# A change to a kernel

A Trainium2 kernel in Tile for eight cores. Each change is traced through the code before it is run; then its result is given, and at the end why.

## The inputs

From the reference program:

~~~python
kernel_name = 'mk_audio_tower_d2_tok_audfeat512_r4_1dc763'
~~~

The reference program's inputs, by name, type and shape, before any split over the cores:

~~~text
x: bfloat16 [64, 256, 64]
L0_tok_weight: bfloat16 [128, 192]
L0_tok_bias: bfloat16 [1, 128]
L0_attn_W_v: bfloat16 [128, 128]
L0_attn_W_theta: bfloat16 [128, 128]
L0_ffn_Wq: bfloat16 [1024, 128]
L0_ffn_bq: bfloat16 [1024]
L0_ffn_keys: bfloat16 [8, 2, 128, 64]
L0_ffn_w_down_embed: bfloat16 [16384, 128]
L0_ffn_w_up_embed: bfloat16 [16384, 128]
L1_attn_Wq: bfloat16 [128, 512]
L1_attn_Wk: bfloat16 [128, 512]
L1_attn_Wv: bfloat16 [128, 512]
L1_attn_Wo: bfloat16 [512, 128]
L1_attn_bo: bfloat16 [128]
L1_ffn_attn_w: bfloat16 [128, 1]
L1_ffn_attn_b: bfloat16 [1]
L1_ffn_gate_w: bfloat16 [128, 8]
L1_ffn_gate_b: bfloat16 [8]
L1_ffn_w1: bfloat16 [8, 128, 512]
L1_ffn_b1: bfloat16 [8, 512]
L1_ffn_w2: bfloat16 [8, 512, 128]
L1_ffn_b2: bfloat16 [8, 128]
~~~

## The kernel

This version passes the check below. Parts that the changes do not touch are left out, as marked.

~~~python
import numpy as np
import ml_dtypes
import concourse.bass as bass
import concourse.tile as tile
from concourse import mybir
BF = mybir.dt.bfloat16
F32 = mybir.dt.float32
I32 = mybir.dt.int32
U32 = mybir.dt.uint32
ALU = mybir.AluOpType
ACTF = mybir.ActivationFunctionType
AX = mybir.AxisListType
PSUM = bass.MemoryType.PSUM
DRAM = bass.MemoryType.DRAM
B, S, D = 8, 85, 128
N = B * S
HALF = 4 * S
def input_shard_spec():
    return {"x": (("core_a", "core_b", "hbm"), None, None)}
class K:
    def __init__(self, tc, ins, outs):
        self.tc, self.nc, self.ins, self.outs = tc, tc.nc, ins, outs
    def const(self, arr, dt, name):
        nc = self.nc
        t = self.wp.tile(list(arr.shape), dt, name=name)
        src = nc.inline_tensor(arr, name="c_" + name)
        nc.scalar.dma_start(out=t[:], in_=src[tuple(slice(None) for _ in arr.shape)])
# ... lines 28 to 30 left out
    def bankpair(self):
        return self.psX.tile([128, 2, 512], F32, name="px2")
    def bank(self, dt=F32):
        return self.psM.tile([128, 512 if dt == F32 else 1024], dt, name="pm")
    def bankc(self, dt=F32):
        return self.psC.tile([128, 512 if dt == F32 else 1024], dt, name="pc")
    def layernorm(self, h, out, lo, hi):
        nc = self.nc
        n = hi - lo
        hb = self.lp.tile([128, HALF], BF, name="ln_hb")
        nc.scalar.copy(hb[:, 0:n], h[:, lo:hi])
        ps = self.bankpair()
        mp, vp = ps[:, 0, 0:n], ps[:, 1, 0:n]
        nc.tensor.matmul(mp, self.onesd[:], hb[:, 0:n], start=True, stop=True)
        xc = self.lp.tile([128, HALF], F32, name="ln_xc")
        nc.vector.tensor_tensor(out=xc[:, 0:n], in0=h[:, lo:hi], in1=mp, op=ALU.subtract)
        yield
        nc.scalar.activation(out=hb[:, 0:n], in_=xc[:, 0:n], func=ACTF.Square)
        nc.tensor.matmul(vp, self.onesd[:], hb[:, 0:n], start=True, stop=True)
        rs = self.lp.tile([128, HALF], F32, name="ln_rs")
        yield
        nc.scalar.activation(out=rs[:, 0:n], in_=vp, func=ACTF.Ln, bias=self.eps[:])
        nc.scalar.activation(out=rs[:, 0:n], in_=rs[:, 0:n], func=ACTF.Exp, scale=-0.5)
        nc.vector.tensor_tensor(out=out[:, lo:hi], in0=xc[:, 0:n], in1=rs[:, 0:n], op=ALU.mult)
    def run(self):
        tc, nc, ins = self.tc, self.nc, self.ins
        from contextlib import ExitStack
        with ExitStack() as es:
            P = lambda **k: es.enter_context(tc.tile_pool(**k))
            T = dict(reuse_waits="tile")
            self.wp = P(name="w", bufs=1)
            self.psX = P(name="psX", bufs=2, space=PSUM)
            self.psM = P(name="psM", bufs=2, space=PSUM)
            self.psC = P(name="psC", bufs=2, space=PSUM)
            self.dp = P(name="dram", bufs=1, space=DRAM)
            self.lp = P(name="lnp", bufs=2, **T)
            self.ip = P(name="gidx", bufs=1, **T)
            self.gp = P(name="g", bufs=4, **T)
            self.gt2 = P(name="g2", bufs=2, **T)
            with ExitStack() as ds:
                D = lambda **k: ds.enter_context(tc.tile_pool(**k))
                self.pw = D(name="pw", bufs=1, **T)
                self.sp = D(name="ps", bufs=2, **T)
                with (tc.tile_pool(name="fw", bufs=1, **T) as self.fw, tc.tile_pool(name="fs", bufs=2, **T) as self.fs,
                      tc.tile_pool(name="wdn", bufs=4, **T) as self.wdp, tc.tile_pool(name="il", bufs=3, **T) as self.ilp):
                    self.setup()
                    self.front_weights()
                    for _ in zip(self.front(0), self.front(1)):
                        pass
                    self.peer_weights()
                    self.build_tables()
                self.gxp = D(name="gx", bufs=2, **T)
                self.op = D(name="oh", bufs=2, **T)
# ... lines 84 to 102 stand in the diff
        self.pin()
        self.xt = [self.fw.tile([S, 4, 192], BF, name="xt%d" % k) for k in range(2)]
        for k in (1, 0):
            nc.sync.dma_start(out=self.xt[k][:], in_=ins["x"][4 * k:4 * k + 4, 0:255, :].rearrange("b (n t) d -> n b (t d)", t=3))
        self.tw = self.fw.tile([128, 192], BF, name="tw")
        nc.scalar.dma_start(out=self.tw[:], in_=ins["L0_tok_weight"][:, :])
        self.identb = self.const(np.eye(128).astype(bf), BF, "identb")
        self.wv0 = self.fw.tile([128, 2, 128], BF, name="wv0")
        nc.scalar.dma_start(out=self.wv0[:, 0, :], in_=ins["L0_attn_W_theta"][:, :])
        nc.scalar.dma_start(out=self.wv0[:, 1, :], in_=ins["L0_attn_W_v"][:, :])
        self.tb = self.fw.tile([1, 128], BF, name="tb")
        nc.scalar.dma_start(out=self.tb[:], in_=ins["L0_tok_bias"][:, :])
        self.onesd = wp.tile([128, 128], BF, name="onesd")
        nc.vector.memset(self.onesd[:], 1.0 / 128)
        self.ones = wp.tile([128, HALF], BF, name="ones")
        nc.vector.memset(self.ones[:], 1.0)
        self.eps = wp.tile([128, 1], F32, name="eps")
# ... lines 120 to 126 left out
        self.codes = wp.tile([128, 128], I32, name="codes")
        nc.gpsimd.iota(self.codes[:], [[1, 128]], base=0, channel_multiplier=0)
        self.identf = self.const(np.eye(128).astype(np.float32), F32, "identf")
        self.wdn, self.wu = [], self.pw.tile([128, 128, 128], BF, name="wu")
        wd = ins["L0_ffn_w_down_embed"].rearrange("(i j) d -> i j d", j=128)
        wu = ins["L0_ffn_w_up_embed"].rearrange("(i j) d -> i j d", j=128)
        for c in range(8):
            js = slice(c * 16, c * 16 + 16)
            nc.sync.dma_start(out=self.wu[:, js, :], in_=wu[:, js, :])
            t = self.wdp.tile([128, 16, 128], BF, name="wdn")
            nc.sync.dma_start(out=t[:], in_=wd[:, js, :])
            self.wdn.append(t)
        self.table = self.dp.tile([16384, 256], BF, name="table")
        self.iota = self.pw.tile([128, 128, CP], BF, name="iota")
        nc.gpsimd.iota(self.iota[:], [[1, 128], [0, CP]], base=0, channel_multiplier=0, allow_small_or_imprecise_dtypes=True)
    def load_back(self):
        nc, ins, wp = self.nc, self.ins, self.bw
        bf = ml_dtypes.bfloat16
        def row(name, n, src):
            t = wp.tile([1, n], BF, name=name)
            nc.sync.dma_start(out=t[:], in_=src)
# ... lines 148 to 150 left out
        for k in "qkv":
            t = wp.tile([128, 512], BF, name="aw" + k)
            nc.sync.dma_start(out=t[:], in_=ins["L1_attn_W" + k][:, :])
            self.aw.append(t)
        self.awo = wp.tile([128, 4, 128], BF, name="awo")
        nc.sync.dma_start(out=self.awo[:], in_=ins["L1_attn_Wo"].rearrange("(c p) o -> p c o", p=128))
        self.wp, keep = wp, self.wp
        self.mask = self.const(np.triu(np.ones((S, S))).astype(bf), BF, "mask")
# ... lines 159 to 162 left out
        self.wp = keep
# ... lines 164 to 166 left out
        self.fgb = row("fgb", 8, one(ins["L1_ffn_gate_b"]))
        self.fgw = wp.tile([128, 8], BF, name="fgw")
        nc.sync.dma_start(out=self.fgw[:], in_=ins["L1_ffn_gate_w"][:, :])
        bb = wp.tile([40, 128], BF, name="bb")
        nc.sync.dma_start(out=bb[0:32, :], in_=ins["L1_ffn_b1"].rearrange("e (c p) -> (e c) p", p=128))
        nc.sync.dma_start(out=bb[32:40, :], in_=ins["L1_ffn_b2"][:, :])
        self.w1 = wp.tile([128, 8, 512], BF, name="w1")
        nc.sync.dma_start(out=self.w1[:], in_=ins["L1_ffn_w1"].rearrange("e d h -> d e h"))
        self.w2 = wp.tile([128, 32, 128], BF, name="w2")
        nc.sync.dma_start(out=self.w2[:], in_=ins["L1_ffn_w2"].rearrange("e (c p) o -> p (e c) o", p=128))
        pt = self.bank(BF)
        nc.tensor.transpose(pt[:, 0:40], bb[:], self.identb[0:40, 0:40])
        self.b12 = wp.tile([128, 40], F32, name="b12")
        nc.vector.tensor_copy(out=self.b12[:], in_=pt[:, 0:40])
        pa = self.bank()
        nc.tensor.matmul(pa[:, 0:128], self.faw[:], self.ones[0:1, 0:128], start=True, stop=True)
        self.awb = wp.tile([128, 128], BF, name="awb")
# ... lines 184 to 199 stand in the diff
        self.wt2 = self.fw.tile([64, 128], BF, name="wt2")
        self.wtv = self.fw.tile([128, 256], BF, name="wtv")
        pt = self.bank(BF)
        nc.tensor.transpose(pt[:, 0:128], self.tw[:, 0:128], self.identb[:])
        nc.tensor.transpose(pt[0:64, 128:256], self.tw[:, 128:192], self.identb[:])
        nc.tensor.transpose(pt[:, 256:384], self.wv0[:, 0, :], self.identb[:])
        nc.tensor.transpose(pt[:, 384:512], self.wv0[:, 1, :], self.identb[:])
        nc.vector.tensor_copy(out=self.wt1[:], in_=pt[:, 0:128])
        nc.vector.tensor_copy(out=self.wt2[:], in_=pt[0:64, 128:256])
        nc.scalar.copy(self.wtv[:], pt[:, 256:512])
        self.h = self.wp.tile([128, N], F32, name="h")
        self.q = self.wp.tile([128, N], BF, name="q")
# ... lines 212 to 214 left out
    def front(self, hf):
        nc, sp = self.nc, self.fs
        h, q, xn = self.h, self.q, self.xn0
        lo, hi = hf * HALF, hf * HALF + HALF
        p1, p2 = self.bank(BF), self.bankc(BF)
        for j in range(4):
            nc.tensor.transpose(p1[:, j * 86:j * 86 + S], self.xt[hf][:, j, 0:128], self.identb[0:S, 0:S])
            nc.tensor.transpose(p2[0:64, j * 86:j * 86 + S], self.xt[hf][:, j, 128:192], self.identb[0:S, 0:S])
        yield
# ... lines 224 to 226 left out
        nc.scalar.copy(s2[:], p2[0:64, 0:344].rearrange("p (b n) -> p b n", b=4)[:, :, 0:S])
        ph = self.bank()
        nc.tensor.matmul(ph[:, 0:HALF], self.wt1[:], s1[:].rearrange("p b n -> p (b n)"), start=True, stop=False)
        nc.tensor.matmul(ph[:, 0:HALF], self.wt2[:], s2[:].rearrange("p b n -> p (b n)"), start=False, stop=False)
        nc.tensor.matmul(ph[:, 0:HALF], self.tb[:], self.ones[0:1, 0:HALF], start=False, stop=True)
        nc.vector.tensor_copy(out=h[:, lo:hi], in_=ph[:, 0:HALF])
        yield
        for _ in self.layernorm(h, xn, lo, hi):
            yield
        tv = sp.tile([S, 4, 256], BF, name="tv")
        pv = self.bankpair()
        for j in range(4):
            b = hf * 4 + j
            nc.tensor.matmul(pv[0:S, j // 2, (j % 2) * 256:(j % 2) * 256 + 256], xn[:, b * S:b * S + S], self.wtv[:], start=True, stop=True)
        nc.scalar.copy(tv[:, 0:2, :], pv[0:S, 0, :].rearrange("p (a b) -> p a b", a=2))
        nc.vector.tensor_copy(out=tv[:, 2:4, :], in_=pv[0:S, 1, :].rearrange("p (a b) -> p a b", a=2))
        yield
        pk = self.bank()
# ... lines 245 to 248 left out
        po = self.bankc()
        for j in range(4):
            b = hf * 4 + j
            o = po[:, j * S:j * S + S]
            nc.tensor.matmul(o, tv[:, j, 128:256], self.onesS[:], start=True, stop=False)
            nc.tensor.matmul(o, kv[:, j, :], xn[:, b * S:b * S + S], start=False, stop=True)
        nc.vector.tensor_tensor(out=h[:, lo:hi], in0=h[:, lo:hi], in1=po[:, 0:HALF], op=ALU.add)
        yield
        for _ in self.layernorm(h, q, lo, hi):
            yield
        yield
    def peer_weights(self):
        nc, wp = self.nc, self.wp
        kt = self.fw.tile([128, 8, 128], BF, name="kt")
        pt = self.bankc(BF)
        for hh in range(8):
            nc.tensor.transpose(pt[:, hh * 128:(hh + 1) * 128], self.keys[:, 2 * hh:2 * hh + 2, :].rearrange("e c f -> e (c f)"), self.identb[:])
        nc.vector.tensor_copy(out=kt[:], in_=pt[:].rearrange("p (a b) -> p a b", a=8))
        pb = self.bank(BF)
# ... lines 268 to 271 left out
        bias = self.pw.tile([1, 8, 2, 128], BF, name="bias")
        for g in range(2):
            pm = self.bankpair()
            for j in range(4):
                hh = g * 4 + j
                for c in range(2):
                    pr = slice(c * 64, c * 64 + 64)
                    nc.tensor.matmul(pm[:, c, j * 128:(j + 1) * 128], self.pwq[pr, hh, :], kt[pr, hh, :], start=True, stop=True)
            src = pm[:].rearrange("p c (a b) -> p a c b", a=4)
            nc.scalar.copy(M[:, g * 4:g * 4 + 4, 0, :], src[:, :, 0, :])
            nc.vector.tensor_copy(out=M[:, g * 4:g * 4 + 4, 1, :], in_=src[:, :, 1, :])
        for g in range(2):
            pm = self.bankpair()
            for j in range(4):
                hh = g * 4 + j
                for c in range(2):
                    pr = slice(c * 64, c * 64 + 64)
                    nc.tensor.matmul(pm[0:1, c, j * 128:(j + 1) * 128], bq[pr, hh:hh + 1], kt[pr, hh, :], start=True, stop=True)
            nc.scalar.copy(bias[:, g * 4:g * 4 + 4, :, :], pm[0:1].rearrange("p c (a b) -> p a c b", a=4))
        self.M, self.bias = M, bias
    def build_tables(self):
# ... lines 293 to 295 left out
        for c in range(8):
            js = slice(c * 16, c * 16 + 16)
            il = self.ilp.tile([128, 16, 2, 128], BF, name="il")
            nc.vector.tensor_copy(out=il[:, :, 0, :], in_=self.wdn[c][:])
            nc.vector.tensor_copy(out=il[:, :, 1, :], in_=self.wu[:, js, :])
            nc.gpsimd.dma_start(out=tv[:, js, :, :], in_=il[:])
            for k in range(2):
                pt = self.bankc(BF)
                for j in range(8):
                    nc.tensor.transpose(pt[:, j * 128:(j + 1) * 128], self.wdn[c][:, k * 8 + j, :], self.identb[:])
                dst = self.wdT[:, c * 16 + k * 8:c * 16 + k * 8 + 8, :]
                nc.scalar.copy(dst, pt[:].rearrange("p (a b) -> p a b", b=128))
    def route(self, n0, T, ex):
        nc, sp = self.nc, self.sp
        Mf = self.M[:].rearrange("d h c e -> d (h c e)")
        bf = self.bias[:].rearrange("d h c e -> d (h c e)")
        v = sp.tile([128, 8, 2, 8], F32, name="v16")
        for j in range(4):
            ps = self.bank()
            nc.tensor.matmul(ps[0:T, :], self.q[:, n0:n0 + T], Mf[:, j * 512:(j + 1) * 512], start=True, stop=False)
            nc.tensor.matmul(ps[0:T, :], self.ones[0:1, 0:T], bf[:, j * 512:(j + 1) * 512], start=False, stop=True)
            sc = sp.tile([128, 4, 128], I32, name="sc")
            nc.vector.scalar_tensor_tensor(out=sc[0:T], in0=ps[0:T, :].bitcast(I32).rearrange("p (a b) -> p a b", a=4), scalar=-128, in1=self.codes[0:T].unsqueeze(1).to_broadcast([T, 4, 128]), op0=ALU.bitwise_and, op1=ALU.bitwise_or)
            for g in range(4):
                nc.vector.max(out=v[0:T, j * 2 + g // 2, g % 2, :], in_=sc[0:T, g, :].bitcast(F32))
        c1 = sp.tile([128, 8, 8], I32, name="c1")
        c2 = sp.tile([128, 8, 8], I32, name="c2")
        nc.vector.tensor_scalar(out=c1[0:T], in0=v[0:T, :, 0, :].bitcast(I32), scalar1=127, scalar2=7, op0=ALU.bitwise_and, op1=ALU.logical_shift_left)
        nc.vector.tensor_scalar(out=c2[0:T], in0=v[0:T, :, 1, :].bitcast(I32), scalar1=127, scalar2=None, op0=ALU.bitwise_and)
        sm = sp.tile([128, 8, 20], F32, name="sm")
        cc = sp.tile([128, 8, 20], I32, name="cc")
        for (a0, na, nb, o) in ((0, 1, 8, 0), (1, 1, 4, 8), (2, 2, 2, 12), (4, 4, 1, 16)):
            shp = [T, 8, na, nb]
            def bc(ap_a, ap_b):
                return ap_a.unsqueeze(3).to_broadcast(shp), ap_b.unsqueeze(2).to_broadcast(shp)
            if na == 1:
                A = lambda t: t.to_broadcast([T, 8, nb])
                sa, sb = v[0:T, :, 0, a0:a0 + 1].to_broadcast([T, 8, nb]), v[0:T, :, 1, 0:nb]
                ca, cb = c1[0:T, :, a0:a0 + 1].to_broadcast([T, 8, nb]), c2[0:T, :, 0:nb]
                so, co = sm[0:T, :, o:o + nb], cc[0:T, :, o:o + nb]
            elif nb == 1:
                sa, sb = v[0:T, :, 0, a0:a0 + na], v[0:T, :, 1, 0:1].to_broadcast([T, 8, na])
                ca, cb = c1[0:T, :, a0:a0 + na], c2[0:T, :, 0:1].to_broadcast([T, 8, na])
                so, co = sm[0:T, :, o:o + na], cc[0:T, :, o:o + na]
            else:
                sa, sb = bc(v[0:T, :, 0, a0:a0 + na], v[0:T, :, 1, 0:nb])
                ca, cb = bc(c1[0:T, :, a0:a0 + na], c2[0:T, :, 0:nb])
                so = sm[0:T, :, o:o + 4].rearrange("p h (a b) -> p h a b", a=na)
                co = cc[0:T, :, o:o + 4].rearrange("p h (a b) -> p h a b", a=na)
            nc.vector.tensor_tensor(out=so, in0=sa, in1=sb, op=ALU.add)
# ... lines 346 to 350 left out
        code = self.ip.tile([128, 8, 8], I32, name="code%d" % n0)
        nc.vector.tensor_scalar(out=code[0:T], in0=top[0:T].bitcast(I32), scalar1=16383, scalar2=None, op0=ALU.bitwise_and)
        nc.vector.tensor_scalar(out=top[0:T].bitcast(I32), in0=top[0:T].bitcast(I32), scalar1=-16384, scalar2=8192, op0=ALU.bitwise_and, op1=ALU.bitwise_or)
        nc.vector.tensor_tensor(out=ex[0:T], in0=top[0:T], in1=top[0:T, :, 0:1].to_broadcast([T, 8, 8]), op=ALU.subtract)
# ... lines 355 to 360 left out
    def softmax(self, ex):
        nc = self.nc
        nc.scalar.activation(out=ex[:], in_=ex[:], func=ACTF.Exp)
        es = self.sp.tile([128, 3, 8], F32, name="es")
        nc.vector.tensor_reduce(out=es[:], in_=ex[:], axis=AX.X, op=ALU.add)
        nc.vector.reciprocal(out=es[:], in_=es[:])
        wt = self.sp.tile([128, 3, 64], BF, name="wt")
        nc.vector.tensor_tensor(out=wt[:].rearrange("p r (h k) -> p r h k", h=8), in0=ex[:], in1=es[:].unsqueeze(3).to_broadcast([128, 3, 8, 8]), op=ALU.mult)
        return wt
    def gather_idx(self, n0, T, code):
        nc, sp = self.nc, self.sp
        P = T // 2
        cw = sp.tile([128, 64], F32, name="cw")
        nc.vector.tensor_copy(out=cw[0:T, :].rearrange("p (h k) -> p h k", h=8), in_=code[0:T])
        pt = self.bank()
        nc.tensor.transpose(pt[0:64, 0:T], cw[0:T, :], self.identf[0:T, 0:T])
        idx = self.ip.tile([128, 64], U32, name="idx%d" % n0)
        pv = pt[0:64, 0:T].rearrange("p (a t) -> p a t", t=2)
        for t in range(2):
            nc.vector.tensor_copy(out=idx[t * 64:t * 64 + 64, 0:P], in_=pv[:, :, t])
        return idx
    def gather_wm(self, n0, T, wt, idx):
        nc, sp = self.nc, self.sp
        P = T // 2
        wm = self.ip.tile([128, 64, 2], BF, name="wm%d" % n0)
        nc.vector.memset(wm[:], 0.0)
        pt = self.bank(BF)
        nc.tensor.transpose(pt[0:64, 0:T], wt[0:T, :], self.identb[0:T, 0:T])
        pv = pt[0:64, 0:T].rearrange("p (a t) -> p a t", t=2)
        for t in range(2):
            nc.vector.tensor_copy(out=wm[t * 64:t * 64 + 64, 0:P, t], in_=pv[:, :, t])
        return [(n0 + 2 * c0, min(CH, P - c0), idx, wm, c0) for c0 in range(0, P, CH)]
    def gather_chunk(self, n0, n, idx, wm, c0):
        nc = self.nc
        g = self.gp.tile([128, CH, 256], BF, name="g")
        for j in range(n):
            nc.gpsimd.indirect_dma_start(out=g[:, j, :], out_offset=None, in_=self.table[:, :], in_offset=bass.IndirectOffsetOnAxis(ap=idx[:, c0 + j:c0 + j + 1], axis=0))
        pg = self.bankc(BF)
        for j in range(n):
# ... lines 400 to 405 stand in the diff
            nc.tensor.matmul(px[:, 2 * j:2 * j + 2], gt[:, j, :], self.q[:, n0 + 2 * j:n0 + 2 * j + 2], start=True, stop=True)
        ge = self.gt2.tile([128, 2 * CH], BF, name="ge")
        if self.in_back:
            x = self.gt2.tile([128, 2 * CH], F32, name="gex")
            u = self.gt2.tile([128, 2 * CH], F32, name="geu")
            x, u = x[:, 0:2 * n], u[:, 0:2 * n]
            nc.vector.tensor_copy(out=x, in_=px)
            nc.vector.tensor_tensor(out=u, in0=x, in1=x, op=ALU.mult)
            nc.vector.tensor_scalar(out=u, in0=u, scalar1=0.044715, scalar2=1.0, op0=ALU.mult, op1=ALU.add)
            nc.vector.tensor_tensor(out=u, in0=u, in1=x, op=ALU.mult)
            nc.scalar.activation(out=u, in_=u, func=ACTF.Exp, scale=-2.0 * float(np.sqrt(2.0 / np.pi)))
            nc.vector.tensor_scalar(out=u, in0=u, scalar1=1.0, scalar2=None, op0=ALU.add)
            nc.vector.reciprocal(out=u, in_=u)
            nc.vector.tensor_tensor(out=ge[:, 0:2 * n], in0=u, in1=x, op=ALU.mult)
        else:
# ... lines 421 to 426 stand in the diff
        nc.vector.tensor_tensor(out=hv, in0=hv, in1=po, op=ALU.add)
    def dense_ij(self, n0, T, code):
        nc, sp = self.nc, self.sp
        P = T // 2
        ij = sp.tile([128, 2, 64], I32, name="ij")
        cf = code[0:T].rearrange("p h k -> p (h k)")
        nc.vector.tensor_scalar(out=ij[0:T, 0, :], in0=cf, scalar1=7, scalar2=None, op0=ALU.logical_shift_right)
        nc.vector.tensor_scalar(out=ij[0:T, 1, :], in0=cf, scalar1=127, scalar2=None, op0=ALU.bitwise_and)
        cw = sp.tile([128, 2, 64], BF, name="cwb")
        nc.vector.tensor_copy(out=cw[0:T], in_=ij[0:T])
        pt = self.bank(BF)
        nc.tensor.transpose(pt[:, 0:T], cw[0:T].rearrange("p a b -> p (a b)"), self.identb[0:T, 0:T])
        ijw = self.ip.tile([128, 3, 64], BF, name="ijw%d" % n0)
        for k in range(2):
            pv = pt[k * 64:k * 64 + 64, 0:T].rearrange("p (a t) -> p a t", t=2)
            for t in range(2):
                nc.vector.tensor_copy(out=ijw[t * 64:t * 64 + 64, k, 0:P], in_=pv[:, :, t])
        return ijw
    def dense_w(self, T, wt, ijw):
        nc = self.nc
        P = T // 2
        pt = self.bank(BF)
        nc.tensor.transpose(pt[0:64, 0:T], wt[0:T, :], self.identb[0:T, 0:T])
        pv = pt[0:64, 0:T].rearrange("p (a t) -> p a t", t=2)
        for t in range(2):
            nc.vector.tensor_copy(out=ijw[t * 64:t * 64 + 64, 2, 0:P], in_=pv[:, :, t])
    def dense_x(self, n0, T, gx):
        nc = self.nc
        for j0 in range(0, 128, 8):
            ps = self.bankpair()
            for j in range(8):
# ... lines 458 to 511 stand in the diff
                next(xg[k], None)
        exg, exd = self.soft("g"), self.soft("d")
        idx = []
        for k, t in enumerate(GT):
            code = self.route(*t, exg[:, k])
            idx.append(self.gather_idx(*t, code))
            xs(0, 5)
        wt = self.softmax(exg)
# ... lines 520 to 542 stand in the diff
        lo, hi = b0 * S, b1 * S
        n, nb = hi - lo, b1 - b0
        self.flush(hi)
        xn = self.xn1
        self.pin()
        for _ in self.layernorm(self.h, xn, lo, hi):
            pass
        yield 3.0
        ek = self.sp.tile([128, 4, HALF], BF, name="ek")
        at = self.sp.tile([128, 4, HALF], BF, name="at")
        for c2 in range(2):
            pk = self.bankpair()
            for a in range(2):
# ... lines 556 to 564 stand in the diff
        nc.tensor.matmul(po[:, 0:n], self.abo[:], self.ones[0:1, 0:n], start=False, stop=True)
        nc.vector.tensor_tensor(out=self.h[:, lo:hi], in0=po[:, 0:n], in1=self.h[:, lo:hi], op=ALU.add)
        yield 1.0
        self.gate(b0, b1)
        yield 8.0
        for _ in self.experts(b0, b1):
            yield 0
        self.clock += 16.0
        yield 2.0
    def attn_seq(self, c0, l0, ek, at):
        nc, sp = self.nc, self.sp
        xs = self.xn1[:, c0:c0 + S]
        ls = slice(l0, l0 + S)
        pqv = self.bankpair()
        nc.tensor.matmul(pqv[0:S, 0, :], xs, self.aw[0][:], start=True, stop=True)
        nc.tensor.matmul(pqv[0:S, 1, :], xs, self.aw[2][:], start=True, stop=True)
        va = sp.tile([S, 8, 65], BF, name="va")
        nc.vector.memset(va[:, :, 64:65], 1.0)
        nc.scalar.copy(va[:, :, 0:64], pqv[0:S, 1, :].rearrange("p (h e) -> p h e", h=8))
# ... lines 584 to 611 stand in the diff
        rr = sp.tile([S, 2, 4], F32, name="rr")
        nc.vector.tensor_tensor(out=rr[:], in0=nv[:, :, :, 64], in1=z[:], op=ALU.max)
# ... lines 614 to 623 stand in the diff
        n, nb = hi - lo, b1 - b0
# ... lines 625 to 702 stand in the diff
        pt = self.bank(BF)
        hv = hb[:, 0:n].rearrange("d (p f) -> d f p", f=f)
        for j in range(f):
            nc.tensor.transpose(pt[0:S, j * 128:(j + 1) * 128], hv[:, j, :], self.identb[:])
        mine = self.bw.tile([128, f * 128], BF, name="mine%d" % b0)
        every = self.bw.tile([128, 8, f * 128], BF, name="every%d" % b0)
        nc.gpsimd.memset(mine[64:128, :], 0.0)
        nc.scalar.copy(mine[0:S, :], pt[0:S, 0:f * 128])
        tc = self.tc
        with tc.collective(replica_groups=[list(range(8))], shared_outs=[every[:]], sems=1) as cc:
            (recv,) = cc.sems
            cc.remote_dma_broadcast_einops(every[:], mine[:], remote_sem=recv, repeat="R p f -> S p R f")
            cc.wait_inc(recv, 16, acquire=[every[:]])
        ov = self.outs[0].rearrange("(r b) n d -> r (b n d)", r=8)[:, lo * 128:hi * 128].rearrange("r (p f) -> p r f", p=S)
        nc.sync.dma_start(out=ov, in_=every[0:S])
CP, CH = 12, 8
DT = [(0, 114), (114, 114), (228, 112)]
# ... lines 720 to 723 left out
~~~

## The check

Each version is built for the chip and then run in the instruction-level simulator with its race detector on. The run must end, and the outputs must be finite and agree with the reference within bounds. A version can fail by a data race, a semaphore race, a deadlock, NaN or inf, wrong values, a read of memory that it has not written, or a refusal by the build. The simulator fills memory that was never written with NaN and refuses most reads of bytes that still belong to an earlier tile. Tile gives a tile its slot at its first write; tiles of one tag take their slots in the order in which the code first writes them, while other ready work may be reordered; a deadlock over slots is found when the kernel is built.

## Change 1, to the kernel above

~~~diff
--- before.py
+++ after.py
@@ -84,19 +84,33 @@
                 self.dense()
             with tc.tile_pool(name="bw", bufs=1, **T) as self.bw, tc.tile_pool(name="bs", bufs=2, **T) as self.sp:
                 self.load_back()
-                with tc.manual_schedule(engines={mybir.EngineType.Activation}):
+                with tc.manual_schedule(engines={mybir.EngineType.PE, mybir.EngineType.Activation, mybir.EngineType.DVE}):
                     for b0, b1 in GROUPS:
                         self.drive(self.back(b0, b1))
     def drive(self, gen):
         for cost in gen:
             self.clock += cost
-            while cost and self.gchunks and self.gpos <= self.clock:
-                self.gather_chunk(*self.gchunks.pop(0))
-                self.gpos += 7.7
+            if cost:
+                self.step()
+    def step(self):
+        live = []
+        for c in self.live:
+            if next(c, None) is not None:
+                live.append(c)
+        self.live = live
+        if self.gchunks and self.gpos <= self.clock:
+            self.start_chunk()
+    def start_chunk(self):
+        c = self.gather_chunk(*self.gchunks.pop(0))
+        next(c)
+        self.live.append(c)
+        self.gpos += 7.8
     def flush(self, n):
         while self.gchunks and self.gchunks[0][0] < n:
-            self.gather_chunk(*self.gchunks.pop(0))
-            self.gpos += 7.7
+            self.clock = max(self.clock, self.gpos)
+            self.step()
+        while self.live:
+            self.step()
     def setup(self):
         tc, nc, ins, wp = self.tc, self.nc, self.ins, self.wp
         bf = ml_dtypes.bfloat16
@@ -184,16 +198,12 @@
         nc.vector.tensor_copy(out=self.awb[:], in_=pa[:, 0:128])
         self.fabr = wp.tile([1, 128], BF, name="fabr")
         nc.vector.tensor_copy(out=self.fabr[:], in_=self.fab[:].to_broadcast([1, 128]))
-        self.gwf = wp.tile([128, 8], F32, name="gwf")
-        nc.vector.tensor_copy(out=self.gwf[:], in_=self.fgw[:])
-        self.gbf = wp.tile([1, 8], F32, name="gbf")
-        nc.vector.tensor_copy(out=self.gbf[:], in_=self.fgb[:])
-        self.onef = wp.tile([1, 128], F32, name="onef")
-        nc.vector.memset(self.onef[:], 1.0)
+        nc.tensor.matmul(pa[:, 128:136], self.ones[0:1, 0:128], self.fgb[:], start=True, stop=True)
+        self.gbb = wp.tile([128, 8], F32, name="gbb")
+        nc.vector.tensor_copy(out=self.gbb[:], in_=pa[:, 128:136])
         self.xn1 = wp.tile([128, N], BF, name="xn1")
         self.xn2 = wp.tile([128, N], BF, name="xn2")
         self.gates = wp.tile([128, 8, 8], F32, name="gates")
-        self.gateb = wp.tile([128, 8, 8], BF, name="gateb")
     def front_weights(self):
         nc = self.nc
         self.wt1 = self.fw.tile([128, 128], BF, name="wt1")
@@ -400,6 +410,7 @@
             nc.tensor.transpose(pg[:, j * 128:(j + 1) * 128], g[:, j, 0:128], self.identb[:])
         gt = self.gt2.tile([128, CH, 128], BF, name="gt")
         nc.scalar.copy(gt[:, 0:n, :], pg[:, 0:n * 128].rearrange("p (a b) -> p a b", b=128))
+        yield 1
         pxo = self.bank()
         px, po = pxo[:, 0:2 * n], pxo[:, 32:32 + 2 * n]
         for j in range(n):
@@ -421,6 +432,7 @@
             nc.scalar.activation(out=ge[:, 0:2 * n], in_=px, func=ACTF.Gelu_apprx_tanh)
         V = self.gt2.tile([128, 2 * CH], BF, name="V")
         nc.vector.tensor_tensor(out=V[:, 0:2 * n], in0=ge[:, 0:2 * n], in1=wm[:, c0:c0 + n, :].rearrange("p a t -> p (a t)"), op=ALU.mult)
+        yield 1
         for j in range(n):
             nc.tensor.matmul(po[:, 2 * j:2 * j + 2], g[:, j, 128:256], V[:, 2 * j:2 * j + 2], start=True, stop=True)
         hv = self.h[:, n0:n0 + 2 * n]
@@ -458,54 +470,55 @@
                 nc.tensor.matmul(ps[:, j // 4, (j % 4) * T:(j % 4 + 1) * T], self.wdT[:, j0 + j, :], self.q[:, n0:n0 + T], start=True, stop=True)
             nc.scalar.activation(out=gx[:, 0:T, j0:j0 + 8].rearrange("p n (a j) -> p a j n", a=2), in_=ps[:, :, 0:4 * T].rearrange("p a (j n) -> p a j n", n=T), func=ACTF.Gelu_apprx_tanh)
             yield
-    def dense_tile(self, n0, T, ijw, gx, nxt):
-        nc, op = self.nc, self.op
-        P = T // 2
-        ng = 0
-        tot = (P + 3) // 4
-        done = 0
-        for c0 in range(0, P, CP):
-            cn = min(CP, P - c0)
-            A = op.tile([128, 128, CP], BF, name="ohA")
-            Bm = op.tile([128, 128, CP], BF, name="ohB")
-            bc = lambda k: ijw[:, k, c0:c0 + cn].unsqueeze(1).to_broadcast([128, 128, cn])
-            io = self.iota[:, :, 0:cn]
-            nc.vector.tensor_tensor(out=A[:, :, 0:cn], in0=io, in1=bc(0), op=ALU.is_equal)
-            nc.vector.tensor_tensor(out=A[:, :, 0:cn], in0=A[:, :, 0:cn], in1=bc(2), op=ALU.mult)
-            nc.vector.tensor_tensor(out=Bm[:, :, 0:cn], in0=io, in1=bc(1), op=ALU.is_equal)
-            for g0 in range(0, cn, 4):
-                n = min(4, cn - g0)
-                pg = self.bankpair()
-                for j in range(n):
-                    for t in range(2):
-                        pr = slice(t * 64, t * 64 + 64)
-                        nc.tensor.matmul(pg[:, t, j * 128:(j + 1) * 128], A[pr, :, g0 + j], Bm[pr, :, g0 + j], start=True, stop=True)
-                src = pg[:, :, 0:n * 128].rearrange("p t (j e) -> p j t e", e=128)
-                r0 = 2 * (c0 + g0)
-                gv = gx[:, r0:r0 + 2 * n, :]
-                if ng % 4 == 3:
-                    gq = gv.rearrange("p (j t) e -> p j t e", t=2)
-                    nc.vector.tensor_tensor(out=gq, in0=src, in1=gq, op=ALU.mult)
-                else:
-                    gs = op.tile([128, 8, 128], BF, name="gs")
-                    nc.scalar.copy(gs[:, 0:2 * n, :].rearrange("p (j t) e -> p j t e", t=2), src)
-                    nc.vector.tensor_tensor(out=gv, in0=gs[:, 0:2 * n, :], in1=gv, op=ALU.mult)
-                ng += 1
-                if nxt is not None:
-                    want = (16 * ng + tot - 1) // tot
-                    while done < want:
-                        next(nxt, None)
-                        done += 1
-                yield 1.7
+    def onehot(self, k, c0):
+        nc = self.nc
+        cn = min(CP, DT[k][1] // 2 - c0)
+        A = self.op.tile([128, 128, CP], BF, name="ohA")
+        Bm = self.op.tile([128, 128, CP], BF, name="ohB")
+        bc = lambda m: self.ijw[k][:, m, c0:c0 + cn].unsqueeze(1).to_broadcast([128, 128, cn])
+        io = self.iota[:, :, 0:cn]
+        self.AB = A, Bm
+        nc.vector.tensor_tensor(out=A[:, :, 0:cn], in0=io, in1=bc(0), op=ALU.is_equal)
+        yield
+        nc.vector.tensor_tensor(out=A[:, :, 0:cn], in0=A[:, :, 0:cn], in1=bc(2), op=ALU.mult)
+        yield
+        nc.vector.tensor_tensor(out=Bm[:, :, 0:cn], in0=io, in1=bc(1), op=ALU.is_equal)
+    def g_matmul(self, k, c0, g0, n, AB):
+        A, Bm = AB
+        pg = self.bankpair()
+        for j in range(n):
+            for t in range(2):
+                pr = slice(t * 64, t * 64 + 64)
+                self.nc.tensor.matmul(pg[:, t, j * 128:(j + 1) * 128], A[pr, :, g0 + j], Bm[pr, :, g0 + j], start=True, stop=True)
+        return pg
+    def g_apply(self, pg, k, c0, g0, n, direct):
+        nc = self.nc
+        src = pg[:, :, 0:n * 128].rearrange("p t (j e) -> p j t e", e=128)
+        r0 = 2 * (c0 + g0)
+        gv = self.gx[k][:, r0:r0 + 2 * n, :]
+        if direct:
+            gq = gv.rearrange("p (j t) e -> p j t e", t=2)
+            nc.vector.tensor_tensor(out=gq, in0=src, in1=gq, op=ALU.mult)
+        else:
+            gs = self.op.tile([128, 8, 128], BF, name="gs")
+            nc.scalar.copy(gs[:, 0:2 * n, :].rearrange("p (j t) e -> p j t e", t=2), src)
+            nc.vector.tensor_tensor(out=gv, in0=gs[:, 0:2 * n, :], in1=gv, op=ALU.mult)
+    def up(self, k):
+        nc = self.nc
+        n0, T = DT[k]
         po = self.bankc()
         for j in range(128):
-            nc.tensor.matmul(po[:, 0:T], self.wu[:, j, :], gx[:, 0:T, j], start=(j == 0), stop=(j == 127))
+            nc.tensor.matmul(po[:, 0:T], self.wu[:, j, :], self.gx[k][:, 0:T, j], start=(j == 0), stop=(j == 127))
+            if j % 32 == 31 and j < 127:
+                yield
         nc.vector.tensor_tensor(out=self.h[:, n0:n0 + T], in0=self.h[:, n0:n0 + T], in1=po[:, 0:T], op=ALU.add)
-        yield 4.0
+        yield
     def dense(self):
+        nc, tc = self.nc, self.tc
         self.in_back = False
-        self.gchunks = []
-        gx = [self.gxp.tile([128, 114, 128], BF, name="gx") for _ in DT[:2]]
+        self.gchunks, self.live = [], []
+        self.clock, self.gpos = 0.0, 0.0
+        self.gx = gx = [self.gxp.tile([128, 114, 128], BF, name="gx") for _ in DT[:2]]
         xg = [self.dense_x(*DT[k], gx[k]) for k in range(2)]
         def xs(k, n):
             for _ in range(n):
@@ -520,23 +533,68 @@
         for k, t in enumerate(GT):
             self.gchunks += self.gather_wm(*t, wt[:, k, :], idx[k])
         xs(0, 16)
-        ijw = []
+        ijw = self.ijw = []
         for k, t in enumerate(DT):
             code = self.route(*t, exd[:, k])
             ijw.append(self.dense_ij(*t, code))
-            self.gather_chunk(*self.gchunks.pop(0))
+            for _ in self.gather_chunk(*self.gchunks.pop(0)):
+                pass
             xs(1, 5)
         wt = self.softmax(exd)
         for k, t in enumerate(DT):
             self.dense_w(t[1], wt[:, k, :], ijw[k])
         xs(1, 16)
         self.clock = self.gpos = 0.0
-        for k, t in enumerate(DT):
-            nxt = None
-            if k == 1:
-                gx.append(self.gxp.tile([128, 114, 128], BF, name="gx"))
-                nxt = self.dense_x(*DT[2], gx[2])
-            self.drive(self.dense_tile(*t, ijw[k], gx[k], nxt))
+        E = mybir.EngineType
+        with tc.manual_schedule(engines={E.PE, E.Activation, E.DVE}):
+            chunks = [(k, c0) for k, t in enumerate(DT) for c0 in range(0, t[1] // 2, CP)]
+            for _ in self.onehot(*chunks[0]):
+                pass
+            AB = {chunks[0]: self.AB}
+            groups = []
+            for ci, (k, c0) in enumerate(chunks):
+                cn = min(CP, DT[k][1] // 2 - c0)
+                groups += [(ci, k, c0, g0, min(4, cn - g0)) for g0 in range(0, cn, 4)]
+            oh, ohk = None, None
+            ups, x2 = [], None
+            pg = self.g_matmul(*groups[0][1:], AB[chunks[0]])
+            for i, (ci, k, c0, g0, n) in enumerate(groups):
+                if g0 == 0:
+                    if oh is not None:
+                        for _ in oh:
+                            pass
+                    oh = None
+                    if ci + 1 < len(chunks):
+                        oh, ohk = self.onehot(*chunks[ci + 1]), chunks[ci + 1]
+                        next(oh)
+                        AB[ohk] = self.AB
+                last = i + 1 == len(groups) or groups[i + 1][0] != ci
+                if last and oh is not None:
+                    for _ in oh:
+                        pass
+                    oh = None
+                self.g_apply(pg, k, c0, g0, n, i % 4 == 3)
+                if i + 1 < len(groups):
+                    nx = groups[i + 1]
+                    pg = self.g_matmul(*nx[1:], AB[chunks[nx[0]]])
+                if oh is not None:
+                    next(oh, None)
+                if ups and i % 15 >= 2:
+                    if next(ups[0], 1) == 1:
+                        ups.pop(0)
+                        if k == 1:
+                            gx.append(self.gxp.tile([128, 114, 128], BF, name="gx"))
+                            x2 = self.dense_x(*DT[2], gx[2])
+                if x2 is not None:
+                    next(x2, None)
+                    next(x2, None)
+                if i + 1 == len(groups) or groups[i + 1][1] != k:
+                    ups.append(self.up(k))
+                self.clock += 1.75
+                self.step()
+            for u in ups:
+                for _ in u:
+                    pass
         self.in_back = True
     def back(self, b0, b1):
         nc = self.nc
@@ -556,9 +614,9 @@
                 c = 2 * c2 + a
                 nc.tensor.matmul(pk[:, a, 0:n], self.aw[1][:, c * 128:(c + 1) * 128], xn[:, lo:hi], start=True, stop=True)
             nc.scalar.activation(out=ek[:, 2 * c2:2 * c2 + 2, 0:n], in_=pk[:, :, 0:n], func=ACTF.Exp)
-        for b in range(b0, b1):
-            self.attn_seq(b * S, b * S - lo, ek, at)
-            yield 3.5
+        for b in range(b0, b1, 2):
+            for _ in zip(*[self.attn_seq(c * S, c * S - lo, ek, at) for c in (b, b + 1)]):
+                yield 1.2
         po = self.bankc()
         for c in range(4):
             nc.tensor.matmul(po[:, 0:n], self.awo[:, c, :], at[:, c, 0:n], start=(c == 0), stop=False)
@@ -584,28 +642,34 @@
         pq = pqv[0:S, 0, :].rearrange("p (h e) -> p h e", h=8)
         qm = sp.tile([S, 8], F32, name="qm")
         nc.vector.tensor_reduce(out=qm[:], in_=pq, axis=AX.X, op=ALU.max)
+        yield 1
         qs = sp.tile([S, 8, 64], F32, name="qs")
         nc.vector.tensor_tensor(out=qs[:], in0=pq, in1=qm[:].unsqueeze(2).to_broadcast([S, 8, 64]), op=ALU.subtract)
         qe = sp.tile([S, 8, 64], BF, name="qe")
         nc.scalar.activation(out=qe[:], in_=qs[:], func=ACTF.Exp)
+        yield 1
         pt = self.bank(BF)
         for c in range(4):
             nc.tensor.transpose(pt[:, c * 86:c * 86 + S], qe[:, 2 * c:2 * c + 2, :].rearrange("p a b -> p (a b)"), self.identb[0:S, 0:S])
         qt = sp.tile([128, 4, S], BF, name="qt")
         nc.scalar.copy(qt[:], pt[:, 0:344].rearrange("p (c n) -> p c n", c=4)[:, :, 0:S])
+        yield 1
         sT = sp.tile([S, 2, 4, S], BF, name="sT")
         pss = self.bankpair()
         for c in range(4):
             for a in range(2):
                 pr = slice(a * 64, a * 64 + 64)
                 nc.tensor.matmul(pss[0:S, a, c * S:(c + 1) * S], ek[pr, c, ls], qt[pr, c, :], start=True, stop=True)
+        yield 1
         for a in range(2):
             nc.vector.tensor_tensor(out=sT[:, a], in0=pss[0:S, a, 0:4 * S].rearrange("m (c n) -> m c n", c=4), in1=self.mask[:].unsqueeze(1).to_broadcast([S, 4, S]), op=ALU.mult)
+        yield 1
         pn = self.bankpair()
         for c in range(4):
             nc.tensor.matmul(pn[0:S, 0, 264 + 2 * c:266 + 2 * c], qt[:, c, :], self.bones[:], start=True, stop=True)
         for hh in range(8):
             nc.tensor.matmul(pn[0:S, hh // 4, (hh % 4) * 65:(hh % 4) * 65 + 65], sT[:, hh % 2, hh // 2, :], va[:, hh, :], start=True, stop=True)
+        yield 1
         z = sp.tile([S, 2, 4], F32, name="qz")
         nc.scalar.mul(z[:], pn[0:S, 0, 264:272].rearrange("p (g h) -> p g h", g=2), 8e-3)
         nv = pn[0:S, :, 0:260].rearrange("p g (h e) -> p g h e", h=4)
@@ -614,10 +678,12 @@
         nc.vector.reciprocal(out=rr[:], in_=rr[:])
         ao = sp.tile([S, 8, 64], BF, name="ao")
         nc.vector.tensor_tensor(out=ao[:].rearrange("p (g h) e -> p g h e", g=2), in0=nv[:, :, :, 0:64], in1=rr[:].unsqueeze(3).to_broadcast([S, 2, 4, 64]), op=ALU.mult)
+        yield 1
         pa = self.bank(BF)
         for c in range(4):
             nc.tensor.transpose(pa[:, c * 86:c * 86 + S], ao[:, 2 * c:2 * c + 2, :].rearrange("p a b -> p (a b)"), self.identb[0:S, 0:S])
         nc.scalar.copy(at[:, :, ls], pa[:, 0:344].rearrange("p (c n) -> p c n", c=4)[:, :, 0:S])
+        yield 1
     def gate(self, b0, b1):
         nc, sp = self.nc, self.sp
         lo, hi = b0 * S, b1 * S
@@ -625,78 +691,96 @@
         xn = self.xn2
         for _ in self.layernorm(self.h, xn, lo, hi):
             pass
-        ps = self.bank()
-        nc.tensor.matmul(ps[:, 0:n], self.awb[:], xn[:, lo:hi], start=True, stop=False)
-        nc.tensor.matmul(ps[:, 0:n], self.fabr[:], self.ones[0:1, 0:n], start=False, stop=True)
-        pv = ps[:, 0:n].rearrange("p (b s) -> p b s", b=nb)
-        m = sp.tile([128, 4], F32, name="fm")
-        m = m[:, 0:nb]
-        nc.vector.tensor_reduce(out=m, in_=pv, axis=AX.X, op=ALU.max)
-        sc = sp.tile([128, HALF], F32, name="fsc")
-        s3 = sc[:, 0:n].rearrange("p (b s) -> p b s", b=nb)
-        nc.vector.tensor_tensor(out=s3, in0=pv, in1=m.unsqueeze(2).to_broadcast([128, nb, S]), op=ALU.subtract)
-        nc.scalar.activation(out=s3, in_=s3, func=ACTF.Exp)
+        PB = 32 * nb
+        ps = self.bankpair()
+        a, lg = ps[0:PB, 0, 0:S], ps[:, 1, 0:9 * nb].rearrange("p (b e) -> p b e", e=9)
+        gt = ps[0:S, 0, 128:128 + 8 * nb].rearrange("p (b e) -> p b e", e=8)
+        for b in range(nb):
+            xb = xn[:, lo + b * S:lo + b * S + S]
+            o = ps[32 * b:32 * b + 32, 0, 0:S]
+            nc.tensor.matmul(o, self.awb[:, 0:32], xb, start=True, stop=False, tile_position=(0, 32 * b))
+            nc.tensor.matmul(o, self.fabr[:, 0:32], self.ones[0:1, 0:S], start=False, stop=True, tile_position=(0, 32 * b))
+        for b in range(nb):
+            nc.tensor.matmul(gt[:, b, :], xn[:, lo + b * S:lo + b * S + S], self.fgw[:], start=True, stop=True)
+        m = sp.tile([128, 1], F32, name="fm")
+        nc.vector.tensor_reduce(out=m[0:PB], in_=a, axis=AX.X, op=ALU.max)
+        nc.vector.tensor_scalar(out=m[0:PB], in0=m[0:PB], scalar1=-1.0, scalar2=None, op0=ALU.mult)
+        ea = sp.tile([128, S], F32, name="fea")
+        nc.scalar.activation(out=ea[0:PB], in_=a, func=ACTF.Exp, bias=m[0:PB])
+        gs = sp.tile([S, 4, 9], F32, name="gsm")
+        nc.vector.memset(gs[:], 1.0)
+        nc.vector.tensor_copy(out=gs[:, 0:nb, 0:8], in_=gt)
+        pt = self.bank()
+        nc.tensor.transpose(pt[0:S, 0:PB], ea[0:PB], self.identf[0:PB, 0:PB])
+        aT = sp.tile([S, 4, 128], F32, name="faT")
+        nc.vector.tensor_copy(out=aT[:, 0:nb], in_=pt[0:S, 0:PB].rearrange("p (b k) -> p b k", k=32)[:, :, 0:1].to_broadcast([S, nb, 128]))
+        for b in range(nb):
+            nc.tensor.matmul(lg[:, b, :], aT[:, b, :], gs[:, b, :], start=True, stop=True)
         z = sp.tile([128, 4], F32, name="fz")
         z = z[:, 0:nb]
-        nc.vector.tensor_reduce(out=z, in_=s3, axis=AX.X, op=ALU.add)
-        nc.vector.reciprocal(out=z, in_=z)
-        nc.vector.tensor_tensor(out=s3, in0=s3, in1=xn[:, lo:hi].rearrange("p (b s) -> p b s", b=nb), op=ALU.mult)
-        pl = sp.tile([128, 4], F32, name="fpl")
-        pl = pl[:, 0:nb]
-        nc.vector.tensor_reduce(out=pl, in_=s3, axis=AX.X, op=ALU.add)
-        nc.vector.tensor_tensor(out=pl, in0=pl, in1=z, op=ALU.mult)
-        plb = sp.tile([128, 4, 128], F32, name="fplb")
-        nc.vector.tensor_copy(out=plb[:, 0:nb], in_=pl.unsqueeze(2).to_broadcast([128, nb, 128]))
-        pg = self.bank()
-        for b in range(nb):
-            nc.tensor.matmul(pg[:, b * 8:b * 8 + 8], plb[:, b, :], self.gwf[:], start=True, stop=False)
-            nc.tensor.matmul(pg[:, b * 8:b * 8 + 8], self.onef[:], self.gbf[:], start=False, stop=True)
-        gl = self.gates[:, b0:b1, :]
-        nc.vector.tensor_copy(out=gl, in_=pg[:, 0:8 * nb].rearrange("p (b e) -> p b e", b=nb))
+        gl = sp.tile([128, 4, 8], F32, name="fgl")
+        gl = gl[:, 0:nb]
+        bc = lambda ap: ap.to_broadcast([128, nb, 8])
+        nc.vector.reciprocal(out=z.unsqueeze(2), in_=lg[:, :, 8:9])
+        nc.vector.tensor_tensor(out=gl, in0=lg[:, :, 0:8], in1=bc(z.unsqueeze(2)), op=ALU.mult)
+        nc.vector.tensor_tensor(out=gl, in0=gl, in1=self.gbb[:].unsqueeze(1).to_broadcast([128, nb, 8]), op=ALU.add)
         t8 = sp.tile([128, 4, 8], F32, name="t8")
         for b in range(nb):
             nc.vector.max(out=t8[:, b, :], in_=gl[:, b, :])
+        ge = sp.tile([128, 4, 8], F32, name="fge")
+        ge = ge[:, 0:nb]
+        nc.vector.tensor_tensor(out=ge, in0=gl, in1=bc(t8[:, 0:nb, 0:1]), op=ALU.subtract)
+        nc.scalar.activation(out=ge, in_=ge, func=ACTF.Exp)
         mk = sp.tile([128, 4, 8], F32, name="mk")
         mk = mk[:, 0:nb]
-        bc = lambda ap: ap.to_broadcast([128, nb, 8])
         nc.vector.tensor_tensor(out=mk, in0=gl, in1=bc(t8[:, 0:nb, 1:2]), op=ALU.is_ge)
-        nc.vector.tensor_tensor(out=gl, in0=gl, in1=bc(t8[:, 0:nb, 0:1]), op=ALU.subtract)
-        nc.scalar.activation(out=gl, in_=gl, func=ACTF.Exp)
-        nc.vector.tensor_reduce(out=z, in_=gl, axis=AX.X, op=ALU.add)
+        nc.vector.tensor_tensor(out=mk, in0=ge, in1=mk, op=ALU.mult)
+        nc.vector.tensor_reduce(out=z, in_=ge, axis=AX.X, op=ALU.add)
+        z2 = sp.tile([128, 4], F32, name="fz2")
+        z2 = z2[:, 0:nb]
+        nc.vector.tensor_reduce(out=z2, in_=mk, axis=AX.X, op=ALU.add)
+        nc.vector.scalar_tensor_tensor(out=z, in0=z, scalar=1e-9, in1=z2, op0=ALU.mult, op1=ALU.add)
         nc.vector.reciprocal(out=z, in_=z)
-        nc.vector.tensor_tensor(out=gl, in0=gl, in1=bc(z.unsqueeze(2)), op=ALU.mult)
-        nc.vector.tensor_tensor(out=gl, in0=gl, in1=mk, op=ALU.mult)
-        nc.vector.tensor_reduce(out=z, in_=gl, axis=AX.X, op=ALU.add)
-        nc.vector.tensor_scalar(out=z, in0=z, scalar1=1e-9, scalar2=None, op0=ALU.add)
-        nc.vector.reciprocal(out=z, in_=z)
-        nc.vector.tensor_tensor(out=gl, in0=gl, in1=bc(z.unsqueeze(2)), op=ALU.mult)
+        nc.vector.tensor_tensor(out=self.gates[:, b0:b1, :], in0=mk, in1=bc(z.unsqueeze(2)), op=ALU.mult)
     def experts(self, b0, b1):
         nc, sp = self.nc, self.sp
         lo, hi = b0 * S, b1 * S
         n, nb = hi - lo, b1 - b0
         xs = self.xn2[:, lo:hi]
-        acc = sp.tile([128, HALF], F32, name="acc")
-        ac3 = acc[:, 0:n]
-        for e in range(8):
-            ht = sp.tile([128, 4, HALF], BF, name="ht")
-            for c2 in range(2):
-                ps = self.bankpair()
-                for a in range(2):
-                    c = c2 * 2 + a
-                    nc.tensor.matmul(ps[:, a, 0:n], self.w1[:, e, c * 128:(c + 1) * 128], xs, start=True, stop=True)
-                for a in range(2):
-                    c = c2 * 2 + a
-                    nc.scalar.activation(out=ht[:, c, 0:n], in_=ps[:, a, 0:n], func=ACTF.Gelu, bias=self.b12[:, e * 4 + c:e * 4 + c + 1])
-            p2 = self.bank()
-            for c in range(4):
-                nc.tensor.matmul(p2[:, 0:n], self.w2[:, e * 4 + c, :], ht[:, c, 0:n], start=(c == 0), stop=(c == 3))
+        prev = None
+        def finish(e, p2):
             eo = sp.tile([128, HALF], F32, name="eo")
             nc.scalar.activation(out=eo[:, 0:n], in_=p2[:, 0:n], func=ACTF.Gelu, bias=self.b12[:, 32 + e:33 + e])
             for b in range(nb):
                 bs = slice(b * S, b * S + S)
                 hs = slice(lo + b * S, lo + b * S + S)
                 nc.vector.scalar_tensor_tensor(out=self.h[:, hs], in0=eo[:, bs], scalar=self.gates[:, b0 + b, e:e + 1], in1=self.h[:, hs], op0=ALU.mult, op1=ALU.add)
-            yield
+        def first(e, c2):
+            ps = self.bankpair()
+            for a in range(2):
+                c = c2 * 2 + a
+                nc.tensor.matmul(ps[:, a, 0:n], self.w1[:, e, c * 128:(c + 1) * 128], xs, start=True, stop=True)
+            return ps
+        units = [(e, c2) for e in range(8) for c2 in range(2)]
+        pend = first(*units[0])
+        for u, (e, c2) in enumerate(units):
+            if c2 == 0:
+                ht = sp.tile([128, 4, HALF], BF, name="ht")
+            ps = pend
+            if u + 1 < 16:
+                pend = first(*units[u + 1])
+            for a in range(2):
+                c = c2 * 2 + a
+                nc.scalar.activation(out=ht[:, c, 0:n], in_=ps[:, a, 0:n], func=ACTF.Gelu, bias=self.b12[:, e * 4 + c:e * 4 + c + 1])
+            if c2 == 0 and prev is not None:
+                finish(*prev)
+            if c2 == 1:
+                p2 = self.bank()
+                for c in range(4):
+                    nc.tensor.matmul(p2[:, 0:n], self.w2[:, e * 4 + c, :], ht[:, c, 0:n], start=(c == 0), stop=(c == 3))
+                prev = (e, p2)
+                yield
+        finish(*prev)
         f = n // S
         hb = sp.tile([128, HALF], BF, name="hb")
         nc.vector.tensor_copy(out=hb[:, 0:n], in_=self.h[:, lo:hi])
~~~

### Trace

1. The diff, hunk by hunk.
   - run/drive/flush: PE and DVE join Activation in the manual schedule. `gather_chunk` becomes a generator advanced by `step`, with a `live` list.
   - load_back: `gwf`, `gbf`, `onef` and `gateb` go. `gbb` [128,8] comes from a matmul into `pa[:, 128:136]`.
   - gather_chunk: two yields. `pxo` (tag pm, 2 slots) is held over one of them.
   - dense: `dense_tile` becomes `onehot`, `g_matmul`, `g_apply` and `up`. Tags ohA, ohB, gs, gx, px2 and pc are touched.
   - attn_seq: eight yields, two sequences zipped.
   - gate: rewritten with column tiles and token logits in one px2 pair plus one pm bank.
   - experts: first matmuls one unit ahead, second half finished late.

2. Chunk life. `start_chunk` runs stage 1 (gather, transposes into a pc bank, copy to `gt`). The next `step` runs stage 2 (`pxo`, gelu, `V`), and the one after runs stage 3 (matmul to `po`, add into `h`). The yields give 1 and exhaustion gives None, so `is not None` keeps the right ones. Can two chunks hold both pm slots? The worst case is `flush`, which starts one per step. With A, B, C in order, A's stage 3 precedes B's stage 2, and C's stage 1 comes last. One `pxo` is open after any step. In the order of the code `g` has at most two live of 4 slots; `gt` and `V` have at most two of 2. This closes.

3. Does `flush` end and complete every chunk? `self.clock = max(self.clock, self.gpos)` makes each step start one, so `gchunks` shrinks. Then `while self.live` steps until the list is empty. A further start in that loop consumes a finite list. Every chunk with n0 below `hi` has finished its add into `h` before the layernorm is issued.

4. A chunk may still be live when `dense` returns. Its `idx` and `wm` come from `ip`, `g` from `gp`, `gt` and `V` from `gt2`, `q` and `h` from `wp`; all are opened outside `ds`. `in_back` is read at stage 2, and either branch writes `ge`. load_back takes pm banks `pt` and then `pa` with at most one `pxo` held. `pt` ends with the b12 copy, so `pa` finds a slot.

5. Group counts in dense. T=114 gives P=57: chunks of 12, 12, 12, 12, 9, which is 3 groups each and 15 in all. T=112 gives P=56, last chunk 8, so 14. The totals are i=0..14, 15..29 and 30..43. One-hots for chunk 0 are written in full before `g_matmul(*groups[0][1:], ...)`. At i=0, `next(oh)` writes the next A, then its multiply follows after the apply. At i=1, Bm is written. At i=2 `last` drains `oh` before the matmul for i=3 is issued. Chunk 2's A reuses chunk 0's slot, and chunk 0's last matmul was already issued at i=1. DVE therefore waits only on earlier PE work. For the two-group chunk the `last` drain covers whatever remains.

6. `up(0)` is appended at i=14 and runs at i=17, 18, 19 and 20, with the add in the last of these. At i=21 `next(ups[0], 1)` gives 1 and pops; ordinary yields give None, and `None == 1` is false. There k is 1, so the third `gx` is created; its slot is that of `gx[0]`, whose last reader is the up matmul at i=20. `dense_x` needs 16 advances, two per group from i=21, so it ends at i=28. Tile 2 is first applied at i=30. At i=36 `up(1)` pops with k=2, so no fourth `gx` is made. `up(2)` is drained after the loop.

7. Could program order on PE meet a slot held for later work? `up` holds one pc bank over four trips while a chunk's `pg` takes the other and frees it by its copy within stage 1. px2 holds the next `pg` plus one `dense_x` tile, freed by its own activation, and the current `pg` was read before the next was filled. No wait points forward in the printed order. The `up` accumulation stays in its own bank, so other `start=True` matmuls do not clear its bits; the Trainium skill's PSUM page confines that clear to the written bank and quadrants.

8. Zipped attention. The two `pqv` fill px2 until both `qs` subtractions. Then two `pss` live until the `sT` products, then two `pn` until `ao`. Each pair is read before the next is first written. Chunks between stages use pm and pc only. `pt` and `pa` are freed by a copy within the stage, beside one `pxo`. Each sp tag has two tiles in two slots. `zip` stops on the first generator after the last `yield 1`, and both have copied into `at` by then. An odd group would drop into `b + 1` past the end; GROUPS is left out, so no finding rests on it.

9. Gate placement. Each `o` covers partitions 32b..32b+31 with column tile 32b and row tile 0, agreeing with the operands' start partitions. All PB=32·nb rows of `a` are written. `gt` with `start=True` in that bank clears bits, not data, after the `a` sums are complete in PE order. Is there a collision between ACT's Exp on `a` and DVE's copy of `gt` in one bank? Tile serializes two engines on one bank of a tensor. The matmuls share row start 0, so no two different row tiles write the bank.

10. Gate values. `awb` has equal columns, so 32 of them give the same token score. `m` is negated and serves as bias, so `ea = exp(a - max)`. The fp32 transpose gives pt[0:85, 0:PB], and column 0 of each 32 is broadcast to 128. `gs` column 8 keeps its memset 1.0. Hence `lg` is the weighted sum of token logits with the weight sum in column 8. Dividing and adding `gbb` equals pooling and then projecting. The old normalisation (p·mask)/(Σp·mask + 1e-9) with p=ge/z becomes mk/(z2 + 1e-9·z), which `scalar_tensor_tensor` computes. Each DVE operation takes at most one PSUM tensor. Rows `fgb`, `ones` and `identf` are written earlier.

11. load_back's second `pa` matmul starts in the same bank after `awb` was written; it touches columns 128..135 only, and `gbb` reads exactly those. No printed line reads `gateb`, `gwf` or `onef` any more.

12. Experts. Unit 0 issues `first(0,0)` and then `first(0,1)`; both px2 slots are taken, and unit 0's Gelu frees one before unit 1 issues `first(1,0)`. The last trip u=15 issues none. `p2` of e is read by `finish` at unit (e+1, 0), before the next `p2`; with one stalled `pxo` that is two pm slots. `finish(*prev)` after the loop handles e=7 before `hb` copies `h`. Cost 0 makes `drive` skip `step`.

13. Space: `fsc`, `acc` and the fp32 weights leave. `fea` and `gsm` are smaller, and `faT` matches `fplb`; no growth of note.

14. Nothing followed to a failure. The riskiest access is the pm slot shared by a suspended chunk's `pxo` and the back's banks under fixed engine order; old-first advancing in `for c in self.live` limits it to one. The next risk is the builder's acceptance of `tile_position=(0, 32 * b)` with K=1. The forecast is a pass.

Verdict before the run: it passes the check (chance of passing: 80 in 100).

### Result

The version passed the check.

## Why change 1 passed

A near version deadlocked:

~~~text
concourse.bass_interp.DeadlockException: Deadlock detected!
Tile pm_4209 (needed by I-4210, InstMatmult from kernel.py::418) is waiting for a slot of tag 'pm' (without tag= or offset=, a tile's tag is its name) of pool 'psM' (bufs=2); all of that tag's slots are held by pm_4165, pm_4187.
Tile g_4522 (needed by I-4525, InstDMACopy from kernel.py::408) is waiting for a slot of tag 'g' (without tag= or offset=, a tile's tag is its name) of pool 'g' (bufs=4); all of that tag's slots are held by g_4048, g_4084, g_4120, g_4319.
If the tiles on a line above must be live at the same time, raise bufs= for their tag or give some of them another tag.
[cut]
~~~

From that version to this one:

~~~diff
--- before.py
+++ after.py
@@ -99,5 +99,5 @@
                 live.append(c)
         self.live = live
-        while self.gchunks and self.gpos <= self.clock:
+        if self.gchunks and self.gpos <= self.clock:
             self.start_chunk()
     def start_chunk(self):
@@ -109,5 +109,4 @@
         while self.gchunks and self.gchunks[0][0] < n:
             self.clock = max(self.clock, self.gpos)
-            self.start_chunk()
             self.step()
         while self.live:
~~~

The easiest place to break is the two-slot tag pm. A suspended `gather_chunk` keeps `pxo` from its px matmuls until its third stage adds `po` into `h`. With PE order fixed by `manual_schedule`, a third `pxo` written before either older chunk's third stage can never get a slot.

The passing `step` advances every live chunk oldest first and then starts at most one (`if self.gchunks and self.gpos <= self.clock`). No two chunks therefore stand at the same stage: the older finishes before the next takes `pxo`, so one is open after any step. `flush` starts chunks only through that `step`.

The near version had `while` there, so a clock more than 7.8 ahead of `gpos` started several chunks in one call, and `flush` added a `self.start_chunk()` before the `self.step()` of its first loop. Chunks at equal stage then take `pxo` together. The message shows this: pm_4209, wanted by the matmul I-4210, waits while pm_4165 and pm_4187 hold both slots, and the gather of g_4522 finds four g tiles held. Which call started the chunks is not named. Three chunks at one stage need the `while`: with `if`, a step and the extra start in `flush` give at most two between two advances. Whether the extra start supplied the third is not shown, and each line alone was not run. The rule, two slots against the count of open chunks, comes from the code and the message. The build gave no program, so nothing reached a chip.

The trace in hindsight. The forecast was right. Step 2 decided it: with `flush` starting one chunk per step and the oldest advanced first, A's third stage precedes B's second, so one `pxo` is open. Step 3 rightly showed that `flush` ends with `live` empty. The group counts 15, 15 and 14, the trips i=17 to 20 for `up(0)` and the 16 advances ending at i=28 recount correctly. The last sentence of step 5 describes a drain that never runs: the only two-group chunk is the last one, so `oh` is None there. Step 8 left GROUPS open; the pass settles it for this kernel, as it does the doubt over `tile_position` with K=1 as far as the build is concerned.

To carry over. When a helper is split into stages that keep a pool slot across a yield under a fixed engine order, count how many instances one scheduling call can start and whether the oldest releases its slot before a younger one takes its own.
